# A change to a kernel

A Trainium2 kernel in raw Bass. Each change is traced through the code before it is run; then its result is given, and at the end why.

## The inputs

From the reference program:

~~~python
kernel_name = 'mk_metaformer_d1_conv_nchw128_r2_5d9802'
~~~

The reference program's inputs, by name, type and shape:

~~~text
x: float32 [4, 64, 32, 32]
L0_conv_wq: float32 [64, 64]
L0_conv_wk: float32 [64, 64]
L0_conv_wv: float32 [64, 64]
L0_conv_rel_x: float32 [4, 7]
L0_conv_rel_y: float32 [4, 7]
L0_ffn_ffn_w1: float32 [33, 19, 64, 256]
L0_ffn_ffn_b1: float32 [33, 19, 256]
L0_ffn_ffn_w2: float32 [33, 19, 256, 64]
L0_ffn_ffn_b2: float32 [33, 19, 64]
L0_ffn_wq: float32 [33, 19, 64, 64]
L0_ffn_wk: float32 [33, 19, 64, 64]
L0_ffn_wv: float32 [33, 19, 64, 64]
L0_ffn_wo: float32 [33, 19, 64, 64]
L0_ffn_attn_mask: bool [33, 19]
L0_ffn_ffn_mask: bool [33, 19]
~~~

## The kernel

This version passes the check below. Parts that the changes do not touch are left out, as marked.

~~~python
from contextlib import ExitStack
import concourse.bass as bass
from concourse import mybir
F32 = mybir.dt.float32
F32R = mybir.dt.float32r
I32 = mybir.dt.int32
U32 = mybir.dt.uint32
U8 = mybir.dt.uint8
ALU = mybir.AluOpType
ACT = mybir.ActivationFunctionType
X = mybir.AxisListType.X
P = 128
C = 64
HH, WW = 32, 32
NPOS = HH * WW
COLS = 2 * NPOS
KS, PAD = 7, 3
HP, WP = HH + 2 * PAD, WW + 2 * PAD
BR, BC = 8, 16
KR, KC = BR + KS - 1, BC + KS - 1
NKEY = KR * KC
NCH, CH = 3, 103
NPAIR = 16
TX, TY = BC - 1 + 32, BR - 1 + 32
NBLK = NPOS // (BR * BC)
NB, NOPS, HID = 33, 19, 256
NTILE = 16
NT = 2 * NTILE
NKC = NPOS // P
SCALE = float(C) ** -0.5
LN_C_EPS, LN_T_EPS = 1e-6, 1e-5
GBANK = (2, 6, 6, 6)
QBANK, VBANK, BBANK = (0, 1, 7, 7), (4, 5, 7, 7), (2, 3, 6, 7)
W2COLS = 2 * C + 2 + 1
TWICE = ((0, 0), (1, 0), (0, 1), (1, 1))
def build(nc, x, w_q, w_k, w_v, bias_tables, key_onehot, masks, ident, mean_mat, spread_mat, iotas,
          step_masks, attn_pack, ffn_w1, ffn_pack, out):
    with ExitStack() as ctx:
        def sb(name, shape, dt=F32):
            return ctx.enter_context(nc.sbuf_tensor(name, shape, dt))
        def sem(name):
            return ctx.enter_context(nc.semaphore(name))
        ps = ctx.enter_context(nc.psum_tensor("ps", [P, 8, 512], F32))
        eye = sb("eye", [P, P])
        mean_w = sb("mean_w", [P, P + 2 * 32])
        centre_w = sb("centre_w", [P, P])
        spread_w = sb("spread_w", [P, 2, P])
        idle_in = sb("idle_in", [P, 512])
        masks_xy = sb("masks_xy", [P, BR * BC])
        onehot = sb("onehot", [P, NKEY])
        wqk_bd = sb("wqk_bd", [P, P])
        wq_nat = sb("wq_nat", [C, C])
        wk_nat = sb("wk_nat", [C, C])
        wv_bd = sb("wv_bd", [P, P])
        rel_tab = sb("rel_tab", [C, TX + TY])
        tabs = sb("tabs", [P, 2, TX + TY])
        osum = sb("osum", [P, COLS])
        eps_c = sb("eps_c", [P, 2])
        ones_c = sb("ones_c", [P, 1])
        spare = sb("spare", [P, 1])
        x2 = sb("x2", [P, 2, HH, WW])
        xc = sb("xc", [P, COLS])
        sq = sb("sq", [P, COLS])
        h2 = sb("h2", [P, COLS])
        arena = sb("arena", [P, 2 * 2 * NKC * 512])
        n_v = 2 * HP * WP
        q_map = arena[:, 0:COLS].rearrange("p (a x r c) -> p a x r c", a=2, x=2, c=BC)
        q_blk = arena[:, 0:COLS].rearrange("p (a n q) -> p a n q", a=2, q=BR * BC)
        b_map = arena[:, COLS:2 * COLS].rearrange("p (a n r c) -> p a n r c", a=2, r=BR, c=BC)
# ... lines 70 to 79 left out
        masks8 = sb("masks8", [NOPS, 2, NB], U8)
# ... lines 81 to 84 left out
        table = sb("table", [1, NOPS * (NB + 1)], I32)
# ... lines 86 to 95 left out
        vk = late[:, 0:COLS].rearrange("p (b c d) -> p b c d", b=2, d=P)
        pr = late[:, COLS:2 * COLS].rearrange("p (n k) -> p n k", n=2)
        h_pad = late[:, 0:n_v].rearrange("p (a h w) -> p a h w", a=2, w=WP)
        h_in = h_pad[:, :, PAD:PAD + HH, PAD:PAD + WW]
        w1d = sb("w1d", [P, HID])
        w2p = sb("w2p", [P, W2COLS])
        hid = [arena[:, t * COLS:t * COLS + COLS].rearrange("p (a b) -> p a b", a=4) for t in range(2)]
        next_steps = nc.dram_tensor("next_steps", (NOPS, NB + 1), I32, kind="Internal").ap()
        names = """x0_loaded x1_loaded eye_loaded w_loaded c_loaded m_loaded t_loaded mean_loaded s_loaded zeroed w_zeroed eps_set
            idle_set centre_ready centred centre_copied squared var_ready std_ready normed tab_ready tab_copied q_ready q_copied
            v_ready v_copied bias_ready bias_added v_staged scores_ready
            negmax_ready exp_done rinv_ready probs_ready probs_turned pt_copied v_turned
            vk_copied pv_done mixed spread_ready row_turned dve_step op_max decided passed
            info_read ffn_done table_ready table_spilled table_loaded
            inv_ready aw_loaded fw_loaded fold_ready fold_a fold_d g_ready g_high g_low
            vo_ready vo_copied s_ready s_negmax s_exp s_rinv s_prob s_turned s_pt s_pv
            h_ready twice_set twice_ready twice_high twice_low key_high key_twin key_low key_low_twin
            hid_ready relu_act relu_dve hid_down summed stored""".split()
        S = {n: sem(n) for n in names}
# ... lines 115 to 126 left out
            def sections():
                return eng.snap(n_att, min_val=0, max_val=NB) + eng.snap(n_ffn, min_val=0, max_val=NB)
# ... lines 129 to 143 left out
                def section(mask, work, done):
                    with eng.If(eng.snap(mask, min_val=0, max_val=2) > 0):
                        work(eng.snap(n_att, min_val=0, max_val=NB),
                             eng.snap(n_ffn, min_val=0, max_val=NB),
                             eng.snap(event, min_val=0, max_val=NB),
                             eng.snap(eng.snap(step, min_val=0, max_val=NB - 1) * NOPS
                                      + eng.snap(op, min_val=0, max_val=NOPS - 1)))
                        eng.reg_add(done, done, 1)
# ... lines 152 to 155 left out
            def run(attention, feed_forward):
                eng.reg_mov(last, step)
                with eng.Fori(step, NB, stride):
                    run_event(attention, feed_forward)
                    eng.reg_alu(stride, step, last, op=ALU.subtract)
                    eng.reg_mov(last, step)
            return load_next, run, sections
        @block.sync
        def _(sp):
            sp.dma_start(mean_w[:], mean_mat).then_inc(S["mean_loaded"], 16)
            sp.dma_start(x2[0:C, 0], x_parts[0][0]).then_inc(S["x0_loaded"], 16)
            sp.dma_start(x2[0:C, 1], x_parts[1][0]).then_inc(S["x1_loaded"], 16)
            for r in range(2):
                for odd in range(2):
                    sp.dma_start(spread_w[C * r:C * r + C, odd, :],
                                 spread_mat[C * r:C * r + C, 2 * (2 * r + odd), :]).then_inc(S["s_loaded"], 16)
            sp.wait_ge(S["w_zeroed"], 1)
            for h in range(2):
                sp.dma_start(wv_bd[C * h:C * h + C, C * h:C * h + C], w_v).then_inc(S["w_loaded"], 16)
            sp.dma_start(masks_xy[:], masks).then_inc(S["c_loaded"], 16)
            sp.dma_start(onehot[:], key_onehot).then_inc(S["c_loaded"], 16)
            sp.wait_ge(S["table_ready"], 1)
            sp.dma_start(next_steps, ahead_i[:]).then_inc(S["table_spilled"], 16)
            sp.wait_ge(S["table_spilled"], 16)
            sp.dma_start(table[:], next_steps.rearrange("p n -> (p n)").unsqueeze(0)
                         ).then_inc(S["table_loaded"], 16)
            def attention(a, f, ev, row):
                sp.wait_ge(S["fold_d"], a + 1)
                sp.dma_start(wa[:], attn_pack[bass.ds(row, 1)].rearrange("o c k d -> (o c) k d")
                             ).then_inc(S["aw_loaded"], 16)
            def feed_forward(a, f, ev, row):
                sp.wait_ge(S["ffn_done"], f + 1)
                for h in range(2):
                    sp.dma_start(w1d[C * h:C * h + C, :],
                                 ffn_w1[bass.ds(row, 1)].rearrange("o c k -> (o c) k")
                                 ).then_inc(S["fw_loaded"], 16)
                sp.dma_start(w2p[:], ffn_pack[bass.ds(row, 1)].rearrange("o p k -> (o p) k")
                             ).then_inc(S["fw_loaded"], 16)
            load_next, run, sections = routing(sp)
# ... lines 195 to 197 left out
            for j in range(4):
                sp.wait_ge(S["summed"], base + j + 1)
                sp.sem_inc(S["passed"], 1)
                for h in range(2):
                    sp.dma_start(o_parts[j // 2][h][:, (j % 2) * 512:(j % 2) * 512 + 512],
                                 osum[C * h:C * h + C, j * 512:j * 512 + 512]).then_inc(S["stored"], 16)
            sp.wait_ge(S["stored"], 16 * 8)
        @block.gpsimd
        def _(pool):
            nc.gpsimd.memset(ones_c[:], 1.0)
            nc.gpsimd.memset(wv_bd[:], 0.0)
            nc.gpsimd.memset(tabs[:], 0.0)
            nc.gpsimd.memset(wqk_bd[:], 0.0).then_inc(S["w_zeroed"], 1)
            nc.gpsimd.memset(h_pad[:], 0.0)
            nc.gpsimd.memset(v_pad[:], 0.0)
            nc.gpsimd.memset(v_st[:], 0.0)
            nc.gpsimd.memset(prob[:], 0.0)
            nc.gpsimd.memset(qk_bd[:], 0.0)
            nc.gpsimd.memset(vo_bd[:], 0.0).then_inc(S["zeroed"], 1)
            for p in range(NPAIR):
                b2, hb, xb = p // 8, p % 8 // 2, p % 2
                pool.wait_ge(S["v_copied"], 2 * b2 + (1 if hb == 0 else 2))
                if p >= 2:
                    pool.wait_ge(S["v_turned"], p - 1)
                src = v_pad[:, b2:b2 + 1, BR * hb:BR * hb + KR, BC * xb:BC * xb + KC]
                nc.gpsimd.tensor_tensor(
                    v_st[:, xb, 0:NKEY].rearrange("p (a r c) -> p a r c", a=1, c=KC), src,
                    ones_c[:].unsqueeze(2).unsqueeze(3).broadcast_to([P, 1, KR, KC]), ALU.mult
                    ).then_inc(S["v_staged"], 1)
            def add_up(j):
                s = slice(j * 512, j * 512 + 512)
                nc.gpsimd.tensor_tensor(osum[:, s], x2f[:, s], h2[:, s], ALU.add
                                        ).then_inc(S["summed"], 1)
            pool.wait_ge(S["h_ready"], 4)
            for j in range(4):
                add_up(j)
        @block.tensor
        def _(pe):
            def centre(j):
                nc.tensor.matmul(ps[:, j, :], centre_w[:], x2f[:, j * 512:j * 512 + 512],
                                 start=True, stop=True).then_inc(S["centred"], 1)
            def variance(k, j):
                pe.wait_ge(S["squared"], 4 * k + j + 1)
                if j >= 2:
                    pe.wait_ge(S["h_ready" if k else "normed"], j - 1)
                for s in range(4):
                    mm = nc.tensor.matmul(ps[32 * s:32 * s + 32, 4 + 2 * (j % 2), 0:P], mean_w[:, P:P + 32],
                                          sq[:, j * 512 + P * s:j * 512 + P * s + P], start=True, stop=True)
                mm.then_inc(S["var_ready"], 1)
            def spread(k, j):
                pe.wait_ge(S["inv_ready"], 4 * k + j + 1)
                for odd in range(2):
                    for r in range(2):
                        mm = nc.tensor.matmul(ps[:, 4 + 2 * (j % 2) + r, P * odd:P * odd + P],
                                              spread_w[C * r:C * r + C, odd, :],
                                              sq[C * r:C * r + C, j * 512:j * 512 + P], start=True, stop=True)
                mm.then_inc(S["spread_ready"], 1)
            pe.wait_ge(S["idle_set"], 1)
            for i in range(3):
                nc.tensor.matmul(ps[:, 6, :], idle_in[:, 0:P], idle_in[:], start=True, stop=True)
            pe.wait_ge(S["t_loaded"], 48)
            for h in range(2):
                nc.tensor.matmul(ps[C * h:C * h + C, 7, 0:TX + TY], wq_nat[:], rel_tab[:],
                                 start=True, stop=True)
            for h in range(2):
                mm = nc.tensor.matmul(ps[C * h:C * h + C, 7, P:P + C], wq_nat[:], wk_nat[:],
                                      start=True, stop=True)
            mm.then_inc(S["tab_ready"], 1)
            for i in range(2):
                nc.tensor.matmul(ps[:, 6, :], idle_in[:, 0:P], idle_in[:], start=True, stop=True)
            def queries(j):
                pe.wait_ge(S["normed"], j + 1)
                r0 = 16 * (j % 2)
                nc.tensor.matmul(ps[:, QBANK[j], :], wqk_bd[:], h_in[:, j // 2, r0:r0 + 16, :],
                                 start=True, stop=True).then_inc(S["q_ready"], 1)
            def values(j):
                pe.wait_ge(S["normed"], 3)
                r0 = 16 * (j % 2)
                nc.tensor.matmul(ps[:, VBANK[j], :], wv_bd[:], h_in[:, j // 2, r0:r0 + 16, :],
                                 start=True, stop=True).then_inc(S["v_ready"], 1)
            def biases(a, half):
                pe.wait_ge(S["normed"], 2 + 2 * a)
                bank = BBANK[2 * a + half]
                by_row = ps[:, bank, :].rearrange("p (x n r c) -> p x n r c", x=2, n=4, r=BR)
                by_col = ps[:, bank, :].rearrange("p (x r c) -> p x r c", x=2, c=8)
                rows = h_in[:, a].rearrange("p (n r) (x c) -> p x n r c", r=BR, x=2)
                cols = h_in[:, a].rearrange("p r (x c) -> p x r c", x=2)
                for i in range(8):
                    c = 8 * half + i
                    for h in range(2):
                        nc.tensor.matmul(by_col[C * h:C * h + 32, :, :, i],
                                         tabs[:, h, BC - 1 - c:BC - 1 - c + 32], cols[:, :, :, c],
                                         start=True, stop=True)
                        mm = nc.tensor.matmul(by_row[C * h + 32:C * h + C, :, :, i, :],
                                              tabs[:, h, TX + BR - 1 - i:TX + BR - 1 - i + 32],
                                              rows[:, :, :, i, 8 * half:8 * half + 8],
                                              start=True, stop=True)
                mm.then_inc(S["bias_ready"], 1)
            pe.wait_ge(S["centre_ready"], 1)
            pe.wait_ge(S["x0_loaded"], 32)
            centre(0)
            centre(1)
            variance(0, 0)
            pe.wait_ge(S["x1_loaded"], 32)
# ... lines 302 to 305 left out
            centre(3)
            pe.wait_ge(S["tab_copied"], 4)
            spread(0, 1)
            variance(0, 2)
            pe.wait_ge(S["centre_copied"], 1)
            queries(0)
            variance(0, 3)
            pe.wait_ge(S["centre_copied"], 2)
            queries(1)
            spread(0, 2)
            pe.wait_ge(S["centre_copied"], 3)
            biases(0, 0)
            spread(0, 3)
            pe.wait_ge(S["centre_copied"], 4)
            biases(0, 1)
            def scores(p):
                a, hb, xb = p // 8, p % 8 // 2, p % 2
                blk = 4 * xb + hb
                if p >= 2:
                    pe.wait_ge(S["exp_done"], p - 1)
                for h in range(2):
                    nc.tensor.matmul(ps[:, 2 * xb + h, 0:NKEY], q_blk[C * h:C * h + C, a, blk, :],
                                     h_pad[C * h:C * h + C, a, BR * hb:BR * hb + KR, BC * xb:BC * xb + KC],
                                     start=True, stop=False)
                for h in range(2):
                    mm = nc.tensor.matmul(ps[:, 2 * xb + h, 0:NKEY], b_blk[C * h:C * h + C, a, blk, :],
                                          onehot[C * h:C * h + C, :], start=False, stop=True)
                mm.then_inc(S["scores_ready"], 1)
            def turn_values(p):
                pp = p % 2
                pe.wait_ge(S["v_staged"], p + 1)
                if p > 0:
                    pe.wait_ge(S["vk_copied"], p)
                for c in range(NCH):
                    mm = nc.tensor.transpose(ps[0:CH, 6, c * P:c * P + P],
                                             v_st[:, pp, c * CH:c * CH + CH], eye[:])
                mm.then_inc(S["v_turned"], 1)
            def turn_probs(p):
# ... lines 344 to 352 left out
            def mix(p):
# ... lines 354 to 358 left out
                for c in range(NCH):
                    for h in range(2):
                        mm = nc.tensor.matmul(ps[C * h:C * h + C, 7, 0:P],
                                              v_key[0:CH, pp, c, C * h:C * h + C],
                                              prob_t[0:CH, pp, h, c, :],
                                              start=(c == 0), stop=(c == NCH - 1))
                mm.then_inc(S["pv_done"], 1)
            pe.wait_ge(S["w_loaded"], 32)
            values(0)
            pe.wait_ge(S["c_loaded"], 32)
            pe.wait_ge(S["q_copied"], 2)
            pe.wait_ge(S["bias_added"], 2)
            scores(0)
            scores(1)
            values(1)
            biases(1, 0)
            pe.wait_ge(S["v_copied"], 2)
            turn_probs(0)
            biases(1, 1)
# ... lines 378 to 387 left out
            for p in range(2, NPAIR - 2):
# ... lines 389 to 395 left out
                if p == 6:
                    pe.wait_ge(S["q_copied"], 4)
                scores(p + 2)
                turn_values(p + 1)
                if p in (2, 3):
                    pe.wait_ge(S["q_copied"], p + 1)
                if p in (4, 5):
                    pe.wait_ge(S["v_copied"], p - 1)
                mix(p)
            def turn_row(bank, src=h2):
                nc.tensor.transpose(ps[0:1, bank, 0:P], src[:, 0:1], eye[:]).then_inc(S["row_turned"], 1)
            turn_probs(14)
            turn_row(1, x2f)
# ... lines 409 to 428 left out
            def attention(a, f, ev, row):
# ... lines 430 to 440 left out
                def twice(c, bank):
                    for h in range(2):
                        mm = nc.tensor.matmul(ps[:, bank + h, :], twice_w[C * h:C * h + C, :],
                                              h2[C * h:C * h + C, c * 512:c * 512 + 512],
                                              start=True, stop=True)
                    mm.then_inc(S["twice_ready"], 1)
                def queries(b2, c):
                    if b2 == 1:
                        pe.wait_ge(S["g_low"], 8 * a + 4 + 2 * c)
                    s0 = b2 * NPOS + c * 512
                    nc.tensor.matmul(ps[:, GBANK[2 * b2 + c], :], qk_bd[:], h2[:, s0:s0 + 512],
                                     start=True, stop=True).then_inc(S["g_ready"], 1)
                def values(b2, cs, bank):
                    for i, c in enumerate(cs):
                        s0 = b2 * NPOS + c * P
                        mm = nc.tensor.matmul(ps[:, bank + i // 4, (i % 4) * P:(i % 4) * P + P],
                                              h2[:, s0:s0 + P], vo_bd[:], start=True, stop=True)
                    mm.then_inc(S["vo_ready"], 1)
# ... lines 459 to 578 left out
        def _(act):
            def load_table(func):
                nc.scalar.activation(spare[:, 0:1], eps_c[:, 0:1], func)
            def square(k, j):
                act.wait_ge(S["centred"], 4 * k + j + 1)
                nc.scalar.activation(sq[:, j * 512:j * 512 + 512], ps[:, j, :],
                                     ACT.Square).then_inc(S["squared"], 1)
                nc.scalar.copy(xc[:, j * 512:j * 512 + 512], ps[:, j, :]).then_inc(S["centre_copied"], 1)
            def root(k, j):
                act.wait_ge(S["var_ready"], 4 * k + j + 1)
                nc.scalar.activation(sq[:, j * 512:j * 512 + P], ps[:, 4 + 2 * (j % 2), 0:P], ACT.Sqrt,
                                     bias=eps_c[:, k:k + 1]).then_inc(S["std_ready"], 1)
            act.dma_start(wq_nat[:], w_q).then_inc(S["t_loaded"], 16)
            act.dma_start(wk_nat[:], w_k).then_inc(S["t_loaded"], 16)
            act.dma_start(rel_tab[:], bias_tables).then_inc(S["t_loaded"], 16)
            act.dma_start(eye[:], ident).then_inc(S["eye_loaded"], 16)
            act.dma_start(x2[C:P, 0], x_parts[0][1]).then_inc(S["x0_loaded"], 16)
            act.dma_start(masks8[:], step_masks).then_inc(S["m_loaded"], 16)
            act.dma_start(iota[:], iotas).then_inc(S["m_loaded"], 16)
            act.dma_start(x2[C:P, 1], x_parts[1][1]).then_inc(S["x1_loaded"], 16)
            act.wait_ge(S["eps_set"], 1)
            load_table(ACT.Sqrt)
            act.wait_ge(S["w_zeroed"], 1)
            act.wait_ge(S["tab_ready"], 1)
            for h in range(2):
                nc.scalar.copy(tabs[C * h:C * h + C, h, :], ps[C * h:C * h + C, 7, 0:TX + TY]
                               ).then_inc(S["tab_copied"], 1)
                nc.scalar.copy(wqk_bd[C * h:C * h + C, C * h:C * h + C], ps[C * h:C * h + C, 7, P:P + C]
                               ).then_inc(S["tab_copied"], 1)
            square(0, 0)
            square(0, 1)
            root(0, 0)
            square(0, 2)
            root(0, 1)
            square(0, 3)
            root(0, 2)
            root(0, 3)
            load_table(ACT.Exp)
            def copy_queries(j):
                act.wait_ge(S["q_ready"], j + 1)
                r0 = 16 * (j % 2)
                nc.scalar.copy(q_map[:, j // 2, :, r0:r0 + 16, :].rearrange("p x r c -> p r x c"),
                               ps[:, QBANK[j], :].rearrange("p (r x c) -> p r x c", x=2, c=BC)
                               ).then_inc(S["q_copied"], 1)
            def copy_projected(j):
                act.wait_ge(S["v_ready"], j + 1)
                r0 = PAD + 16 * (j % 2)
                nc.scalar.copy(v_pad[:, j // 2, r0:r0 + 16, PAD:PAD + WW],
                               ps[:, VBANK[j], :].rearrange("p (r w) -> p r w", w=WW)
                               ).then_inc(S["v_copied"], 1)
            def exps(p):
# ... lines 630 to 633 left out
                for h in range(2):
                    ins = nc.scalar.activation(prob[:, pp, h, 0:NKEY], ps[:, 2 * pp + h, 0:NKEY],
                                               ACT.Exp, bias=negmax[:, pp, h:h + 1],
                                               accum_out=rowsum[:, pp, h:h + 1])
                ins.then_inc(S["exp_done"], 1)
            def copy_turned(p):
                pp = p % 2
                act.wait_ge(S["probs_turned"], p + 1)
                if p >= 2:
                    act.wait_ge(S["pv_done"], p - 1)
                for h in range(2):
                    ins = nc.scalar.copy(prob_t[0:CH, pp, h, :, :],
                                         ps[0:CH, 4 + h, 0:NCH * P].rearrange("p (c q) -> p c q", c=NCH))
                ins.then_inc(S["pt_copied"], 1)
            copy_queries(0)
            copy_queries(1)
# ... lines 650 to 675 left out
            def attention(a, f, ev, row):
                base = act.snap(NT * a)
                def twice_high(c, h, bank):
                    act.wait_ge(S["twice_ready"], 2 * a + c + 1)
                    nc.scalar.copy(h_st[:, 0, h, 0, c * 512:c * 512 + 512], ps[:, bank + h, :]
                                   ).then_inc(S["twice_high"], 1)
                def query_high(b2, c, h):
                    act.wait_ge(S["g_ready"], 4 * a + 2 * b2 + c + 1)
                    nc.scalar.copy(g_st[C * h:C * h + C, b2, h, c * 512:c * 512 + 512],
                                   ps[C * h:C * h + C, GBANK[2 * b2 + c], :]
                                   ).then_inc(S["g_high"], 1)
                def copy_values(i, b2, c0, bank, banks):
                    act.wait_ge(S["vo_ready"], 3 * a + i + 1)
                    nc.scalar.copy(vk[:, b2, c0:c0 + 4 * banks, :],
                                   ps[:, bank:bank + banks, :].rearrange("p b (c d) -> p (b c) d", c=4)
                                   ).then_inc(S["vo_copied"], 1)
                def exps(n):
                    act.wait_ge(S["s_negmax"], base + n + 1)
                    if n >= 2:
                        act.wait_ge(S["s_turned"], base + n - 1)
                    nc.scalar.activation(pr[:, n % 2, :], ps[:, 2 * (n % 2):2 * (n % 2) + 2, :],
                                         ACT.Exp, bias=negmax[:, 0, n % 2:n % 2 + 1],
                                         accum_out=rowsum[:, 0, n % 2:n % 2 + 1]
                                         ).then_inc(S["s_exp"], 1)
                def key_high(c, h):
                    rows, s0 = slice(C * h, C * h + C), c * 512
                    nc.scalar.copy(h_st[rows, 1, h, 0, s0:s0 + 512], h2[rows, NPOS + s0:NPOS + s0 + 512]
                                   ).then_inc(S["key_high"], 1)
                def key_low_twin(c, h):
                    s = slice(c * 512, c * 512 + 512)
                    act.wait_ge(S["key_low"], 4 * a + 2 * c + h + 1)
                    nc.scalar.copy(h_st[C * (1 - h):C * (1 - h) + C, 1, h, 1, s],
                                   h_f[C * h:C * h + C, 1, h, 1, s]).then_inc(S["key_low_twin"], 1)
                act.wait_ge(S["fold_ready"], a + 1)
                for h in range(2):
                    ins = nc.scalar.mul(qk_bd[C * h:C * h + C, C * h:C * h + C],
                                        ps[C * h:C * h + C, 2, 0:C], SCALE)
                ins.then_inc(S["fold_a"], 1)
                twice_high(0, 0, 4)
                query_high(0, 0, 0)
# ... lines 716 to 745 left out
                def relu(t, i):
                    c = i ^ (t // 2)
                    act.wait_ge(S["hid_ready"], 8 * f + 2 * t + i + 1)
                    if t >= 2:
                        act.wait_ge(S["hid_down"], 4 * f + t - 1)
                    nc.scalar.activation(hid[t % 2][:, c, :], ps[:, 4 * (t % 2) + c, :], ACT.Relu,
                                         bias=w2p[:, 2 * C + c:2 * C + c + 1]).then_inc(S["relu_act"], 1)
                def store(t):
                    act.wait_ge(S["hid_down"], 4 * f + t + 1)
                    act.wait_ge(S["summed"], 4)
                    nc.scalar.activation(h2[:, t * 512:t * 512 + 512], ps[:, 4 * (t % 2) + t // 2, :],
                                         ACT.Identity, bias=w2p[:, 2 * C + 2:2 * C + 3]
                                         ).then_inc(S["h_ready"], 1)
# ... lines 759 to 766 left out
        def _(dve):
            nc.vector.memset(idle_in[:], 0.0).then_inc(S["idle_set"], 1)
            nc.vector.memset(eps_c[:, 0:1], LN_C_EPS)
            nc.vector.memset(eps_c[:, 1:2], LN_T_EPS).then_inc(S["eps_set"], 1)
            dve.sem_inc(S["fold_d"], 1)
            dve.sem_inc(S["ffn_done"], 1)
            dve.wait_ge(S["mean_loaded"], 16)
            dve.wait_ge(S["eye_loaded"], 16)
            nc.vector.tensor_tensor(centre_w[:], eye[:], mean_w[:, 0:P], ALU.subtract).then_inc(S["centre_ready"], 1)
            def make_table():
                steps = [0]
                def step(ins):
                    steps[0] += 1
                    ins.then_inc(S["dve_step"], 1)
                    dve.wait_ge(S["dve_step"], steps[0])
                dve.wait_ge(S["m_loaded"], 32)
                step(nc.vector.memset(ahead[:], 4.0 * NB))
                step(nc.vector.tensor_copy(kinds[:], masks8[:]))
                step(nc.vector.scalar_tensor_tensor(kinds[:, 0, :], kinds[:, 1, :], 2.0, kinds[:, 0, :],
                                                    ALU.mult, ALU.add))
                step(nc.vector.tensor_scalar(kinds[:, 1, :], kinds[:, 0, :], 0.0, 4.0 * NB,
                                             ALU.is_equal, ALU.mult))
                step(nc.vector.tensor_tensor(kinds[:, 0, :], kinds[:, 0, :], iota[:], ALU.add))
                step(nc.vector.tensor_tensor(ahead[:, 0, 0:NB], kinds[:, 0, :], kinds[:, 1, :], ALU.max))
                by, at = 1, 0
                while by < NB:
                    step(nc.vector.tensor_tensor(ahead[:, 1 - at, 0:NB], ahead[:, at, 0:NB],
                                                 ahead[:, at, by:by + NB], ALU.min))
                    by, at = 2 * by, 1 - at
                nc.vector.tensor_copy(ahead_i[:], ahead[:, at, 0:NB + 1]).then_inc(S["table_ready"], 1)
            def inverse(k, j):
                rstd = sq[:, j * 512:j * 512 + P]
                dve.wait_ge(S["std_ready"], 4 * k + j + 1)
                nc.vector.reciprocal(rstd, rstd).then_inc(S["inv_ready"], 1)
            def scale(k, j, done="normed"):
                at, bank = j * 512, 4 + 2 * (j % 2)
                dve.wait_ge(S["centre_copied"], 4 * k + j + 1)
                dve.wait_ge(S["spread_ready"], 4 * k + j + 1)
                if k == 0:
                    r0 = 16 * (j % 2)
                    dst = h_in[:, j // 2, r0:r0 + 16, :].rearrange("p (b r) w -> p b r w", b=2)
                else:
                    dst = h2[:, at:at + 512].rearrange("p (b r w) -> p b r w", b=2, w=WW)
                nc.vector.tensor_tensor(dst,
                                        xc[:, at:at + 512].rearrange("p (b r w) -> p b r w", b=2, w=WW),
                                        ps[:, bank:bank + 2, 0:256].rearrange("p b (r w) -> p b r w", w=WW),
                                        ALU.mult).then_inc(S[done], 1)
            make_table()
            dve.wait_ge(S["zeroed"], 1)
            inverse(0, 0)
            inverse(0, 1)
            scale(0, 0)
            scale(0, 1)
            inverse(0, 2)
            inverse(0, 3)
            scale(0, 2)
            scale(0, 3)
            dve.wait_ge(S["c_loaded"], 32)
            def add_bias(a, half):
                dve.wait_ge(S["bias_ready"], 2 * a + half + 1)
                cols = slice(8 * half, 8 * half + 8)
                nc.vector.tensor_tensor(
                    b_map[:, a, :, :, cols],
                    ps[:, BBANK[2 * a + half], :].rearrange("p (n r c) -> p n r c", r=BR, c=8),
                    masks_xy.rearrange("p (n r c) -> p n r c", n=1, r=BR)[:, :, :, cols]
                    .broadcast_to([P, NBLK, BR, 8]), ALU.add).then_inc(S["bias_added"], 1)
            add_bias(0, 0)
            add_bias(0, 1)
            for h in range(2):
                for at in range(2):
                    ins = nc.vector.tensor_copy(twice_w[C * h:C * h + C, C * at:C * at + C],
                                                eye[C * h:C * h + C, C * h:C * h + C])
            ins.then_inc(S["twice_set"], 1)
            def maxima(p):
                pp = p % 2
                dve.wait_ge(S["scores_ready"], p + 1)
                nc.vector.tensor_reduce(negmax[:, pp, :], ps[:, 2 * pp:2 * pp + 2, 0:NKEY], X, ALU.max,
                                        negate=True).then_inc(S["negmax_ready"], 1)
            def normalise(p):
                pp = p % 2
                dve.wait_ge(S["exp_done"], p + 1)
                nc.vector.reciprocal(rinv[:, pp, :], rowsum[:, pp, :]).then_inc(S["rinv_ready"], 1)
                dve.wait_ge(S["rinv_ready"], p + 1)
                for h in range(2):
                    ins = nc.vector.tensor_scalar(prob[:, pp, h, 0:NKEY], prob[:, pp, h, 0:NKEY],
                                                  rinv[:, pp, h:h + 1], None, ALU.mult)
                ins.then_inc(S["probs_ready"], 1)
            def copy_values(p):
                pp = p % 2
                dve.wait_ge(S["v_turned"], p + 1)
                if p >= 2:
                    dve.wait_ge(S["pv_done"], p - 1)
                nc.vector.tensor_copy(v_key[0:CH, pp, :, :],
                                      ps[0:CH, 6, 0:NCH * P].rearrange("p (c d) -> p c d", c=NCH)
                                      ).then_inc(S["vk_copied"], 1)
            def add_mixed(p):
                b2, hb, xb = p // 8, p % 8 // 2, p % 2
                dve.wait_ge(S["pv_done"], p + 1)
                win = x2[:, b2:b2 + 1, BR * hb:BR * hb + BR, BC * xb:BC * xb + BC]
                nc.vector.tensor_tensor(win, win,
                                        ps[:, 7, 0:P].rearrange("p (a r c) -> p a r c", a=1, c=BC),
                                        ALU.add).then_inc(S["mixed"], 1)
# ... lines 869 to 907 left out
            def attention(a, f, ev, row):
                base = dve.snap(NT * a)
                chunks = dve.snap(4 * dve.snap(a + f))
                def twice_low(c, h, bank):
                    s = slice(c * 512, c * 512 + 512)
                    dve.wait_ge(S["twice_high"], 4 * a + TWICE.index((c, h)) + 1)
                    nc.vector.tensor_tensor(h_st[:, 0, h, 1, s], ps[:, bank + h, :], h_f[:, 0, h, 0, s],
                                            ALU.subtract).then_inc(S["twice_low"], 1)
                def query_low(b2, c, h):
                    dve.wait_ge(S["g_high"], 8 * a + 4 * b2 + 2 * c + h + 1)
                    s = slice(c * 512, c * 512 + 512)
                    nc.vector.tensor_tensor(g_st[C * (1 - h):C * (1 - h) + C, b2, h, s],
                                            ps[C * h:C * h + C, GBANK[2 * b2 + c], :],
                                            g_f[C * h:C * h + C, b2, h, s], ALU.subtract
                                            ).then_inc(S["g_low"], 1)
                def maxima(n):
                    dve.wait_ge(S["s_ready"], base + n + 1)
                    nc.vector.tensor_reduce(negmax[:, 0, n % 2:n % 2 + 1],
                                            ps[:, 2 * (n % 2):2 * (n % 2) + 2, :],
                                            mybir.AxisListType.XY, ALU.max, negate=True
                                            ).then_inc(S["s_negmax"], 1)
                def normalise(n):
                    dve.wait_ge(S["s_exp"], base + n + 1)
                    nc.vector.reciprocal(rinv[:, 0, n % 2:n % 2 + 1], rowsum[:, 0, n % 2:n % 2 + 1]
                                         ).then_inc(S["s_rinv"], 1)
                    dve.wait_ge(S["s_rinv"], base + n + 1)
                    nc.vector.tensor_scalar(pr[:, n % 2, :], pr[:, n % 2, :],
                                            rinv[:, 0, n % 2:n % 2 + 1], None, ALU.mult
                                            ).then_inc(S["s_prob"], 1)
                def split_key(c, h):
                    rows, s0 = slice(C * h, C * h + C), c * 512
                    s, cols = slice(s0, s0 + 512), slice(NPOS + s0, NPOS + s0 + 512)
                    nc.vector.tensor_copy(h_st[C * (1 - h):C * (1 - h) + C, 1, h, 0, s], h2[rows, cols]
                                          ).then_inc(S["key_twin"], 1)
                    dve.wait_ge(S["key_high"], 4 * a + 2 * c + h + 1)
                    nc.vector.tensor_tensor(h_st[rows, 1, h, 1, s], h2[rows, cols],
                                            h_f[rows, 1, h, 0, s], ALU.subtract).then_inc(S["key_low"], 1)
                def store(g):
                    s = slice(g * 512, g * 512 + 512)
                    dve.wait_ge(S["s_pv"], 4 * a + g + 1)
                    dve.wait_ge(S["summed"], 4)
                    nc.vector.tensor_copy(h2[:, s], ps[:, 7, :]).then_inc(S["h_ready"], 1)
                    dve.wait_ge(S["h_ready"], chunks + 5 + g)
                    nc.vector.tensor_tensor(osum[:, s], h2[:, s], x2f[:, s], ALU.add).then_inc(S["summed"], 1)
                dve.wait_ge(S["fold_ready"], a + 1)
                for h in range(2):
                    ins = nc.vector.tensor_copy(vo_bd[C * h:C * h + C, C * h:C * h + C],
                                                ps[C * h:C * h + C, 3, 0:C])
                ins.then_inc(S["fold_d"], 1)
                twice_low(0, 0, 4)
                query_low(0, 0, 0)
# ... lines 959 to 986 left out
            def feed_forward(a, f, ev, row):
                chunks = dve.snap(4 * dve.snap(a + f))
                dve.wait_ge(S["fw_loaded"], 48 * (f + 1))
                def relu(t, i):
                    c = i ^ (t // 2)
                    dve.wait_ge(S["hid_ready"], 8 * f + 2 * t + i + 1)
                    if t >= 2:
                        dve.wait_ge(S["hid_down"], 4 * f + t - 1)
                    nc.vector.tensor_scalar(hid[t % 2][:, 2 + c, :], ps[:, 4 * (t % 2) + 2 + c, :],
                                            w2p[:, 2 * C + c:2 * C + c + 1], 0.0, ALU.add, ALU.max
                                            ).then_inc(S["relu_dve"], 1)
                def add_up(t):
                    s = slice(t * 512, t * 512 + 512)
                    dve.wait_ge(S["h_ready"], chunks + 5 + t)
                    nc.vector.tensor_tensor(osum[:, s], h2[:, s], x2f[:, s], ALU.add).then_inc(S["summed"], 1)
# ... lines 1002 to 1005 left out
                        decide(a + f + 1, 6, ev)
                    if t > 0:
                        add_up(t - 1)
                dve.wait_ge(S["h_ready"], chunks + 8)
                dve.sem_inc(S["ffn_done"], 1)
                add_up(3)
            run(attention, feed_forward)
def constants():
    import numpy as np
    key_onehot = np.zeros((P, KR, KC), np.float32)
    masks = np.zeros((P, BR, BC), np.float32)
    for h in range(2):
        for k in range(KC):
            key_onehot[C * h + k, :, k] = 1.0
            for c in range(BC):
                masks[C * h + k, :, c] = 0.0 if 0 <= k - c < KS else -1e30
        for k in range(KR):
            key_onehot[C * h + 32 + k, k, :] = 1.0
            for r in range(BR):
                masks[C * h + 32 + k, r, :] = 0.0 if 0 <= k - r < KS else -1e30
    key_onehot, masks = key_onehot.reshape(P, NKEY), masks.reshape(P, BR * BC)
    ident = np.eye(P, dtype=np.float32)
    mean_mat = np.zeros((P, P + 2 * 32), np.float32)
    spread_mat = np.zeros((P, 8, P), np.float32)
    for h in range(2):
        rows = slice(C * h, C * h + C)
        mean_mat[rows, rows] = 1.0 / C
        for slot in range(2):
            at = P + 32 * slot + 16 * slot + 8 * h
            mean_mat[rows, at:at + 8] = 1.0 / C
            for j in range(4):
                spread_mat[32 * j + 16 * slot + 8 * h, 2 * j + slot, rows] = 1.0
    iotas = np.tile(4.0 * np.arange(NB, dtype=np.float32), (NOPS, 1))
    return key_onehot, masks, ident, mean_mat, spread_mat, iotas
def kernel(x, L0_conv_wq, L0_conv_wk, L0_conv_wv, L0_conv_rel_x, L0_conv_rel_y,
           L0_ffn_ffn_w1, L0_ffn_ffn_b1, L0_ffn_ffn_w2, L0_ffn_ffn_b2,
           L0_ffn_wq, L0_ffn_wk, L0_ffn_wv, L0_ffn_wo, L0_ffn_attn_mask, L0_ffn_ffn_mask):
    import numpy as np
    import concourse.bacc as bacc
    from concourse.bass_utils import run_bass_kernel_spmd
    x = np.ascontiguousarray(x)
    wq, wk, wv = (np.asarray(w) for w in (L0_conv_wq, L0_conv_wk, L0_conv_wv))
    rel_x, rel_y = np.asarray(L0_conv_rel_x), np.asarray(L0_conv_rel_y)
    tables = np.zeros((C, TX + TY), np.float32)
    half = rel_x.shape[0]
    for c in range(C):
        d = c % (2 * half)
        at = BC - 1 if d < half else TX + BR - 1
        tables[c, at:at + KS] = rel_x[d] if d < half else rel_y[d - half]
    n = NB * NOPS
    flat = lambda w: np.asarray(w).reshape((n,) + np.asarray(w).shape[2:])
    turned = lambda w: flat(w).transpose(0, 2, 1)
    attn_pack = np.ascontiguousarray(np.stack(
        [turned(L0_ffn_wq), turned(L0_ffn_wk), turned(L0_ffn_wv), flat(L0_ffn_wo)], axis=2))
    w2 = flat(L0_ffn_ffn_w2).reshape(n, 2, P, C).transpose(0, 2, 1, 3).reshape(n, P, 2 * C)
    b1 = flat(L0_ffn_ffn_b1).reshape(n, 2, P).transpose(0, 2, 1)
    b2 = np.concatenate([flat(L0_ffn_ffn_b2)] * 2, axis=1)[:, :, None]
    ffn_pack = np.ascontiguousarray(np.concatenate([w2, b1, b2], axis=2))
    key_onehot, masks, ident, mean_mat, spread_mat, iotas = constants()
    arrays = {
        "x": x,
        "w_q": np.ascontiguousarray(wq),
        "w_k": np.ascontiguousarray(wk),
        "w_v": np.ascontiguousarray(wv.T),
        "bias_tables": tables,
        "key_onehot": key_onehot, "masks": masks, "ident": ident, "mean_mat": mean_mat, "spread_mat": spread_mat,
        "iotas": iotas,
        "step_masks": np.ascontiguousarray(np.stack([np.asarray(L0_ffn_attn_mask).T,
                                                     np.asarray(L0_ffn_ffn_mask).T], axis=1)),
        "attn_pack": attn_pack,
        "ffn_w1": np.ascontiguousarray(flat(L0_ffn_ffn_w1)),
        "ffn_pack": ffn_pack,
    }
    nc = bacc.Bacc("TRN2", target_bir_lowering=False, num_devices=1)
    handles = {k: nc.dram_tensor(f"in_{k}", a.shape, mybir.dt.from_np(a.dtype), kind="ExternalInput").ap()
               for k, a in arrays.items()}
    out = nc.dram_tensor("out", x.shape, F32, kind="ExternalOutput").ap()
    build(nc, out=out, **handles)
    r = run_bass_kernel_spmd(nc, [{f"in_{k}": a for k, a in arrays.items()}], core_ids=[0])
    return r.results[0]["out"]
~~~

## The check

Each version is built for the chip and then run in the instruction-level simulator with its race detector on. The run must end, and the outputs must be finite and agree with the reference within bounds. A version can fail by a data race, a semaphore race, a deadlock, NaN or inf, wrong values, a read of memory that it has not written, or a refusal by the build. The simulator fills memory that was never written with NaN and refuses most reads of bytes that still belong to an earlier tile.

## Change 1, to the kernel above

~~~diff
--- before.py
+++ after.py
@@ -21,7 +21,8 @@
 NKEY = KR * KC
 NCH, CH = 3, 103
 NPAIR = 16
-TX, TY = BC - 1 + 32, BR - 1 + 32
+XROW, YROW = 64, 96
+TX, TY = 32 + KC - 1, 32 + KR - 1
 NBLK = NPOS // (BR * BC)
 NB, NOPS, HID = 33, 19, 256
 NTILE = 16
@@ -33,8 +34,8 @@
 QBANK, VBANK, BBANK = (0, 1, 7, 7), (4, 5, 7, 7), (2, 3, 6, 7)
 W2COLS = 2 * C + 2 + 1
 TWICE = ((0, 0), (1, 0), (0, 1), (1, 1))
-def build(nc, x, w_q, w_k, w_v, bias_tables, key_onehot, masks, ident, mean_mat, spread_mat, iotas,
-          step_masks, attn_pack, ffn_w1, ffn_pack, out):
+def build(nc, x, w_qk, w_q, w_v, bias_tables, key_onehot, masks, ident, mean_mat, spread_mat, iotas,
+          attn_mask, ffn_mask, attn_pack, ffn_w1, ffn_pack, out):
     with ExitStack() as ctx:
         def sb(name, shape, dt=F32):
             return ctx.enter_context(nc.sbuf_tensor(name, shape, dt))
@@ -46,8 +47,10 @@
         centre_w = sb("centre_w", [P, P])
         spread_w = sb("spread_w", [P, 2, P])
         idle_in = sb("idle_in", [P, 512])
+        masks_in = sb("masks_in", [P, WW])
         masks_xy = sb("masks_xy", [P, BR * BC])
-        onehot = sb("onehot", [P, NKEY])
+        onehot = sb("onehot", [P, KR, WP])
+        wqk = sb("wqk", [C, P])
         wqk_bd = sb("wqk_bd", [P, P])
         wq_nat = sb("wq_nat", [C, C])
         wk_nat = sb("wk_nat", [C, C])
@@ -102,7 +105,7 @@
         hid = [arena[:, t * COLS:t * COLS + COLS].rearrange("p (a b) -> p a b", a=4) for t in range(2)]
         next_steps = nc.dram_tensor("next_steps", (NOPS, NB + 1), I32, kind="Internal").ap()
         names = """x0_loaded x1_loaded eye_loaded w_loaded c_loaded m_loaded t_loaded mean_loaded s_loaded zeroed w_zeroed eps_set
-            idle_set centre_ready centred centre_copied squared var_ready std_ready normed tab_ready tab_copied q_ready q_copied
+            idle_set centre_ready centred centre_copied squared var_ready std_ready normed wk_turned wk_copied tab_ready tab_copied masks_set k_loaded q_ready q_copied
             v_ready v_copied bias_ready bias_added v_staged scores_ready
             negmax_ready exp_done rinv_ready probs_ready probs_turned pt_copied v_turned
             vk_copied pv_done mixed spread_ready row_turned dve_step op_max decided passed
@@ -172,8 +175,12 @@
             sp.wait_ge(S["w_zeroed"], 1)
             for h in range(2):
                 sp.dma_start(wv_bd[C * h:C * h + C, C * h:C * h + C], w_v).then_inc(S["w_loaded"], 16)
-            sp.dma_start(masks_xy[:], masks).then_inc(S["c_loaded"], 16)
-            sp.dma_start(onehot[:], key_onehot).then_inc(S["c_loaded"], 16)
+            for h in range(2):
+                for y in range(2):
+                    sp.dma_start(masks_in[C * h + 32 * y:C * h + 32 * y + 32, :],
+                                 masks[C * y:C * y + 32, :]).then_inc(S["c_loaded"], 16)
+            for h in range(2):
+                sp.dma_start(onehot[C * h:C * h + C], key_onehot[:, 0:KR, :]).then_inc(S["k_loaded"], 16)
             sp.wait_ge(S["table_ready"], 1)
             sp.dma_start(next_steps, ahead_i[:]).then_inc(S["table_spilled"], 16)
             sp.wait_ge(S["table_spilled"], 16)
@@ -214,6 +221,15 @@
             nc.gpsimd.memset(prob[:], 0.0)
             nc.gpsimd.memset(qk_bd[:], 0.0)
             nc.gpsimd.memset(vo_bd[:], 0.0).then_inc(S["zeroed"], 1)
+            pool.wait_ge(S["c_loaded"], 64)
+            for h in range(2):
+                for y in range(2):
+                    rows = slice(C * h + 32 * y, C * h + 32 * y + 32)
+                    src = masks_in[rows, 0:BR].unsqueeze(2) if y else masks_in[rows, 0:BC].unsqueeze(1)
+                    ins = nc.gpsimd.tensor_tensor(
+                        masks_xy[rows, :].rearrange("p (r c) -> p r c", c=BC), src.broadcast_to([32, BR, BC]),
+                        ones_c[rows, :].unsqueeze(2).broadcast_to([32, BR, BC]), ALU.mult)
+            ins.then_inc(S["masks_set"], 1)
             for p in range(NPAIR):
                 b2, hb, xb = p // 8, p % 8 // 2, p % 2
                 pool.wait_ge(S["v_copied"], 2 * b2 + (1 if hb == 0 else 2))
@@ -256,15 +272,16 @@
             for i in range(3):
                 nc.tensor.matmul(ps[:, 6, :], idle_in[:, 0:P], idle_in[:], start=True, stop=True)
             pe.wait_ge(S["t_loaded"], 48)
+            pe.wait_ge(S["eye_loaded"], 16)
+            nc.tensor.transpose(ps[0:C, 5, 0:C], wqk[:, C:P], eye[0:C, 0:C]).then_inc(S["wk_turned"], 1)
             for h in range(2):
                 nc.tensor.matmul(ps[C * h:C * h + C, 7, 0:TX + TY], wq_nat[:], rel_tab[:],
                                  start=True, stop=True)
+            pe.wait_ge(S["wk_copied"], 1)
             for h in range(2):
                 mm = nc.tensor.matmul(ps[C * h:C * h + C, 7, P:P + C], wq_nat[:], wk_nat[:],
                                       start=True, stop=True)
             mm.then_inc(S["tab_ready"], 1)
-            for i in range(2):
-                nc.tensor.matmul(ps[:, 6, :], idle_in[:, 0:P], idle_in[:], start=True, stop=True)
             def queries(j):
                 pe.wait_ge(S["normed"], j + 1)
                 r0 = 16 * (j % 2)
@@ -286,10 +303,10 @@
                     c = 8 * half + i
                     for h in range(2):
                         nc.tensor.matmul(by_col[C * h:C * h + 32, :, :, i],
-                                         tabs[:, h, BC - 1 - c:BC - 1 - c + 32], cols[:, :, :, c],
+                                         tabs[:, h, (-c) % KC:(-c) % KC + 32], cols[:, :, :, c],
                                          start=True, stop=True)
                         mm = nc.tensor.matmul(by_row[C * h + 32:C * h + C, :, :, i, :],
-                                              tabs[:, h, TX + BR - 1 - i:TX + BR - 1 - i + 32],
+                                              tabs[:, h, TX + (-i) % KR:TX + (-i) % KR + 32],
                                               rows[:, :, :, i, 8 * half:8 * half + 8],
                                               start=True, stop=True)
                 mm.then_inc(S["bias_ready"], 1)
@@ -329,7 +346,7 @@
                                      start=True, stop=False)
                 for h in range(2):
                     mm = nc.tensor.matmul(ps[:, 2 * xb + h, 0:NKEY], b_blk[C * h:C * h + C, a, blk, :],
-                                          onehot[C * h:C * h + C, :], start=False, stop=True)
+                                          onehot[C * h:C * h + C, :, 0:KC], start=False, stop=True)
                 mm.then_inc(S["scores_ready"], 1)
             def turn_values(p):
                 pp = p % 2
@@ -365,7 +382,7 @@
                 mm.then_inc(S["pv_done"], 1)
             pe.wait_ge(S["w_loaded"], 32)
             values(0)
-            pe.wait_ge(S["c_loaded"], 32)
+            pe.wait_ge(S["k_loaded"], 32)
             pe.wait_ge(S["q_copied"], 2)
             pe.wait_ge(S["bias_added"], 2)
             scores(0)
@@ -589,16 +606,19 @@
                 nc.scalar.activation(sq[:, j * 512:j * 512 + P], ps[:, 4 + 2 * (j % 2), 0:P], ACT.Sqrt,
                                      bias=eps_c[:, k:k + 1]).then_inc(S["std_ready"], 1)
             act.dma_start(wq_nat[:], w_q).then_inc(S["t_loaded"], 16)
-            act.dma_start(wk_nat[:], w_k).then_inc(S["t_loaded"], 16)
+            act.dma_start(wqk[:], w_qk).then_inc(S["t_loaded"], 16)
             act.dma_start(rel_tab[:], bias_tables).then_inc(S["t_loaded"], 16)
             act.dma_start(eye[:], ident).then_inc(S["eye_loaded"], 16)
             act.dma_start(x2[C:P, 0], x_parts[0][1]).then_inc(S["x0_loaded"], 16)
-            act.dma_start(masks8[:], step_masks).then_inc(S["m_loaded"], 16)
+            act.dma_start(masks8[:, 0, :], attn_mask).then_inc(S["m_loaded"], 16)
+            act.dma_start(masks8[:, 1, :], ffn_mask).then_inc(S["m_loaded"], 16)
             act.dma_start(iota[:], iotas).then_inc(S["m_loaded"], 16)
             act.dma_start(x2[C:P, 1], x_parts[1][1]).then_inc(S["x1_loaded"], 16)
             act.wait_ge(S["eps_set"], 1)
             load_table(ACT.Sqrt)
             act.wait_ge(S["w_zeroed"], 1)
+            act.wait_ge(S["wk_turned"], 1)
+            nc.scalar.copy(wk_nat[:], ps[0:C, 5, 0:C]).then_inc(S["wk_copied"], 1)
             act.wait_ge(S["tab_ready"], 1)
             for h in range(2):
                 nc.scalar.copy(tabs[C * h:C * h + C, h, :], ps[C * h:C * h + C, 7, 0:TX + TY]
@@ -779,7 +799,7 @@
                     steps[0] += 1
                     ins.then_inc(S["dve_step"], 1)
                     dve.wait_ge(S["dve_step"], steps[0])
-                dve.wait_ge(S["m_loaded"], 32)
+                dve.wait_ge(S["m_loaded"], 48)
                 step(nc.vector.memset(ahead[:], 4.0 * NB))
                 step(nc.vector.tensor_copy(kinds[:], masks8[:]))
                 step(nc.vector.scalar_tensor_tensor(kinds[:, 0, :], kinds[:, 1, :], 2.0, kinds[:, 0, :],
@@ -821,7 +841,7 @@
             inverse(0, 3)
             scale(0, 2)
             scale(0, 3)
-            dve.wait_ge(S["c_loaded"], 32)
+            dve.wait_ge(S["masks_set"], 1)
             def add_bias(a, half):
                 dve.wait_ge(S["bias_ready"], 2 * a + half + 1)
                 cols = slice(8 * half, 8 * half + 8)
@@ -1012,18 +1032,19 @@
             run(attention, feed_forward)
 def constants():
     import numpy as np
-    key_onehot = np.zeros((P, KR, KC), np.float32)
-    masks = np.zeros((P, BR, BC), np.float32)
+    key_onehot = np.zeros((C, HP, WP), np.float32)
+    for r in range(KC):
+        key_onehot[r, :, r::KC] = 1.0
+    for r in range(KR):
+        key_onehot[YROW - XROW + r, r::KR, :] = 1.0
+    masks = np.zeros((P, WW), np.float32)
     for h in range(2):
-        for k in range(KC):
-            key_onehot[C * h + k, :, k] = 1.0
-            for c in range(BC):
-                masks[C * h + k, :, c] = 0.0 if 0 <= k - c < KS else -1e30
-        for k in range(KR):
-            key_onehot[C * h + 32 + k, k, :] = 1.0
-            for r in range(BR):
-                masks[C * h + 32 + k, r, :] = 0.0 if 0 <= k - r < KS else -1e30
-    key_onehot, masks = key_onehot.reshape(P, NKEY), masks.reshape(P, BR * BC)
+        for r in range(KC):
+            for w in range(WW):
+                masks[32 * h + r, w] = 0.0 if (r - w) % KC < KS else -1e30
+        for r in range(KR):
+            for y in range(HH):
+                masks[C + 32 * h + r, y] = 0.0 if (r - y) % KR < KS else -1e30
     ident = np.eye(P, dtype=np.float32)
     mean_mat = np.zeros((P, P + 2 * 32), np.float32)
     spread_mat = np.zeros((P, 8, P), np.float32)
@@ -1050,8 +1071,10 @@
     half = rel_x.shape[0]
     for c in range(C):
         d = c % (2 * half)
-        at = BC - 1 if d < half else TX + BR - 1
-        tables[c, at:at + KS] = rel_x[d] if d < half else rel_y[d - half]
+        table, rel, period, length, at = ((0, rel_x, KC, TX, 0) if d < half else (1, rel_y, KR, TY, TX))
+        for t in range(length):
+            if t % period < KS:
+                tables[c, at + t] = rel[d % half, t % period]
     n = NB * NOPS
     flat = lambda w: np.asarray(w).reshape((n,) + np.asarray(w).shape[2:])
     turned = lambda w: flat(w).transpose(0, 2, 1)
@@ -1064,14 +1087,14 @@
     key_onehot, masks, ident, mean_mat, spread_mat, iotas = constants()
     arrays = {
         "x": x,
+        "w_qk": np.ascontiguousarray(np.concatenate([wq.T, wk.T], axis=1)),
         "w_q": np.ascontiguousarray(wq),
-        "w_k": np.ascontiguousarray(wk),
         "w_v": np.ascontiguousarray(wv.T),
         "bias_tables": tables,
         "key_onehot": key_onehot, "masks": masks, "ident": ident, "mean_mat": mean_mat, "spread_mat": spread_mat,
         "iotas": iotas,
-        "step_masks": np.ascontiguousarray(np.stack([np.asarray(L0_ffn_attn_mask).T,
-                                                     np.asarray(L0_ffn_ffn_mask).T], axis=1)),
+        "attn_mask": np.ascontiguousarray(np.asarray(L0_ffn_attn_mask).T),
+        "ffn_mask": np.ascontiguousarray(np.asarray(L0_ffn_ffn_mask).T),
         "attn_pack": attn_pack,
         "ffn_w1": np.ascontiguousarray(flat(L0_ffn_ffn_w1)),
         "ffn_pack": ffn_pack,
~~~

### Trace

1. Hunks in order.
- Constants: XROW=64, YROW=96; TX=32+22-1=53, TY=32+14-1=45, sum 98 (was 86). Sizes `rel_tab`, `tabs`, bank 7 columns.
- Signature: `w_qk`, `attn_mask`, `ffn_mask`.
- New `masks_in` [128,32], `wqk` [64,128]; `onehot` becomes [128,14,38].
- New semaphores wk_turned, wk_copied, masks_set, k_loaded.
- SP: four DMAs into `masks_in` on c_loaded, two into `onehot` on k_loaded.
- Pool: waits c_loaded 64, builds `masks_xy` from `masks_in` and `ones_c`, increments masks_set.
- PE: transpose into bank 5, wait wk_copied, two idle matmuls removed.
- `biases`: modular `tabs` windows. `scores`: `onehot[..., 0:KC]`. PE waits k_loaded 32.
- ACT: loads `wqk`, two mask DMAs, copies bank 5 to `wk_nat`.
- DVE: m_loaded 48; masks_set replaces c_loaded.
- Host: new `key_onehot`, `masks`, `tables`, arrays.

2. Do the DMA counts match their waits? c_loaded: 4×16=64, Pool waits 64. k_loaded: 2×16=32, PE waits 32. m_loaded: 3×16=48, DVE waits 48. t_loaded: `wq_nat`, `wqk`, `rel_tab` give 48, PE waits 48. Each wait is the full sum, so no partial count meets it. Printed c_loaded waits on PE and DVE are both replaced. `masks8[:, 0, :]` is [19,33] uint8, matching the transposed mask; both halves are written before `tensor_copy(kinds[:], masks8[:])`.

3. Is the `wk_nat` chain ordered and correct? The transpose waits t_loaded 48 and eye_loaded 16. ACT issues those DMAs before any wait of its own. ACT then waits eps_set, w_zeroed, wk_turned 1, copies `ps[0:C, 5, 0:C]`, increments wk_copied; PE waits wk_copied 1 before the `wk_nat` matmuls; ACT waits tab_ready afterwards. No cycle. `wqk[:, C:P]` is wk.T; transposed gives wk, the old `wk_nat`. Operands are fp32, 64 partitions from 0 on both, output 64 columns in one bank. While ACT reads bank 5, PE writes only bank 7. Later PE writes to bank 5 (`spread(0,0)`, r=1) follow the wk_copied wait in PE order.

4. Bank 7 and the removed matmuls. Table columns 0:98 stay below the wqk columns 128:192. The removed idle matmuls carried no wait and no increment, and wrote bank 6, which nothing reads until `variance` rewrites it.

5. `biases` windows, x table: start (-c)%22. c=0: 0:32; c=1: 21:53; c=8: 14:46; c=15: 7:39. Largest end 53=TX. Output row k takes t=start+k, t%22=(k-c)%22, value rel[k-c] for 0≤k-c<7 as before. Could a negative k-c wrap below 7? Minimum k-c=-15 gives 7, not below KS. Rows k=22..31 now hold finite periodic values, but `key_onehot` rows 22..31 are zero. The y table: i=0: 53:85; i=1: 66:98; i=7: 60:92; minimum k-i=-7 gives 7. Rows 14..31 meet zero rows 46..63. The scores are unchanged.

6. Host `onehot` and masks. `key_onehot[r, :, r::KC]` restricted to columns 0:22 is one at column r; row 32+r restricted to rows 0:14 is one at row r. The moving operand [64,14,22] has 308 elements = NKEY, strided like the `h_pad` operand beside it. Mask DMA: y=0 takes `masks[0:32]` (x mask, column w), y=1 takes `masks[64:96]` (y mask), landing at partitions 0, 32, 64, 96. x rows broadcast `0:BC` over r; y rows broadcast `0:BR` over c. The modular condition equals the old one by the same minimum of 7. All 128 partitions of `masks_in` and `masks_xy` are written. DVE reads `masks_xy` after masks_set 1, which sits on the last of four Pool instructions.

7. New Pool block, neighbours on the same engine. Operands are SBUF only, both inputs and output on the same 32 partitions. `masks_in` is covered by c_loaded 64. The second input is `ones_c[rows, :]`, written by `nc.gpsimd.memset(ones_c[:], 1.0)`, the first Pool instruction, which has no increment. What orders the new read after that write? The only Pool wait in between is `pool.wait_ge(S["c_loaded"], 64)`.
- SP executes `sp.wait_ge(S["w_zeroed"], 1)` before issuing the `masks_in` DMAs.
- w_zeroed sits on `memset(wqk_bd[:], 0.0)`, the fourth Pool instruction, after the `ones_c` memset.
- The Trainium skill, GPSIMD Engine Reference, states that each core serves its own 16 partitions, starts an instruction after finishing its share of the previous one, and that completion needs all eight cores done with writes landed. So completion of the fourth memset covers the first.
- Chain: `ones_c` memset, w_zeroed, SP wait, DMAs, c_loaded 64, Pool wait, read. The read is also by the core that wrote those partitions. The page's cross-core warning does not apply.

8. Can the new Pool wait deadlock? c_loaded needs SP past w_zeroed, given earlier by Pool; SP's next wait (table_ready) comes after the mask and onehot DMAs. `zeroed` is incremented before the Pool wait, so DVE's `wait_ge(S["zeroed"], 1)` is free. masks_set needs nothing from DVE or PE. The `v_staged` loop follows and waits on v_copied, which comes later from ACT. DVE passes masks_set, `add_bias` gives bias_added, PE proceeds to `scores(0)`.

9. Does a single increment cover four writes? masks_set is on h=1, y=1 (partitions 96..127); earlier instructions write partitions 0..95. The same page says an instruction completes only when all eight cores signal, idle cores sending a dummy request, and each core works in order. Cores 0..5 therefore signal the fourth only after their earlier shares. The memsets with `zeroed` rest on that same in-order property.

10. Space. Growth per partition: `masks_in` 128 B, `wqk` 512 B, `onehot` 14×38×4=2128 against 1232 (+896), `rel_tab` +48, `tabs` +96: 1680 B. Allocation lines are left out, so the total cannot be formed. Four more semaphores bring the list to 72. The bodies of routing, mix, turn_probs, attention and feed_forward are partly left out; the diff does not touch them.

11. Weighing. All counts are full sums, the windows stay in bounds, values equal the old ones, and no wait cycle appears. The riskiest new access is the Pool read of `ones_c`, closed through `sp.wait_ge(S["w_zeroed"], 1)` and `pool.wait_ge(S["c_loaded"], 64)`; next is DVE's read of `masks_xy`, closed by `dve.wait_ge(S["masks_set"], 1)`. The remaining risks are a refusal over space or a broadcast operand, then a reported race on those Pool accesses; none is shown by a printed line. The version is expected to pass.

Verdict before the run: it passes the check (chance of passing: 80 in 100).

### Result

The version failed with a data race.

~~~text
RaceCondition: Serialization hazard (Pool instruction with Q7 core 2 writing SBUF partitions 32-47 then Pool instruction with Q7 core 0 writing SBUF partitions 32-47): the earlier instruction is Pool instruction #14 and engine Pool is only synchronized with Pool instructions through #8 when the current instruction issues; two Q7 cores both reading, or both writing, the same 16 SBUF partitions at the same time can corrupt data and hang the Pool engine (seen on trn2 hardware). Make the Pool engine wait for the earlier instruction's completion before it issues the current one.
Earlier instruction:
I-257 :  PL Memset out=[dt.float32@vo_bd_set:[[128, 128], [1, 128]]] mode=Const constant=0  update:S[zeroed]++1
Current instruction:
I-260 :  PL TensorTensor out=[dt.float32@masks_xy_set+4096:[[128, 32], [1, 128]]] in=[dt.float32@masks_in_set+1024:[[32, 32], [1, 8], [0, 16]], dt.float32@ones_c_set+32:[[1, 32], [0, 8], [0, 16]]] op=AluOpType.mult 
~~~

## Trying a fix

The message names two Pool writers of partitions 32-47. The earlier one, #14 (I-257), is the 128-partition memset of `vo_bd`, where core 2 serves 32-47. The current one, I-260, writes `masks_xy` from offset 4096 = 32×128: the h=0, y=1 product. Cores are counted from its start partition 32, so core 0 serves 32-47. Pool is known complete only through #8, the `wqk_bd` memset: `w_zeroed`, SP's wait, the mask DMAs, `c_loaded`. Step 7 closed only the `ones_c` read. The change's 32-row products set this off; Pool must wait on `zeroed` first. The same slip follows: the first `v_st` product covers all partitions with unshifted cores, and `v_copied` does not depend on `masks_set`. Pool needs that wait too. Among the four products, partitions are disjoint.

~~~diff
--- before.py
+++ after.py
@@ -222,4 +222,5 @@
             nc.gpsimd.memset(qk_bd[:], 0.0)
             nc.gpsimd.memset(vo_bd[:], 0.0).then_inc(S["zeroed"], 1)
+            pool.wait_ge(S["zeroed"], 1)
             pool.wait_ge(S["c_loaded"], 64)
             for h in range(2):
@@ -231,4 +232,5 @@
                         ones_c[rows, :].unsqueeze(2).broadcast_to([32, BR, BC]), ALU.mult)
             ins.then_inc(S["masks_set"], 1)
+            pool.wait_ge(S["masks_set"], 1)
             for p in range(NPAIR):
                 b2, hb, xb = p // 8, p % 8 // 2, p % 2
~~~

The `zeroed` wait covers Pool through #14 before the shifted products, and the `masks_set` wait covers all four before the `v_st` loop returns to full-width core numbering. Both increments come from instructions issued just before, so neither wait can close a cycle, and no count or space total changes. What remains is a fault later in the run that the early stop hid, such as one in a left-out consumer of the altered layout; the traced values give no sign of one. Chance of passing: 88 in 100.

The patched version passed the check.

The run confirms that the reported overlap is gone with Pool waiting on `zeroed`; the patched version was not run on a chip. The patch cures the fault and keeps the change. It gives up overlap between the memsets, the mask products and the first `v_st` product. The `masks_set` wait was not tested alone. "`v_copied` does not depend on `masks_set`" rests partly on left-out ACT lines, though PE issues `values(0)` before waiting on `bias_added`.

## Why change 1 failed

The rule comes from the message: two Q7 cores must not both read, or both write, the same 16 partitions at once, whatever the tensor. Before the change the memsets needed no wait under this rule, among themselves or before the later printed Pool instructions, since those all span 128 partitions and each partition keeps its core. The message reports corruption and hangs from this overlap on trn2 hardware; no chip run of this version is shown.

The trace in hindsight. Step 7 went wrong: "The read is also by the core that wrote those partitions. The page's cross-core warning does not apply." It took a fixed mapping to hold for an instruction starting at partition 32, and it looked only at shared bytes (`ones_c`, `masks_in`). Its chain to `w_zeroed` was right, but it did not note where the chain ends: six memsets, `h_pad` to `vo_bd`, stay unawaited. The printed code shows the slices, with `rows` starting at 32, 64 and 96, and shows no Pool wait on `zeroed`, which the patched version adds.

Step 9's "Cores 0..5" rests on the same mapping; counted from each operand's start partition, cores 0 and 1 serve all four instructions. Its conclusion that `masks_set` covers all four writes still holds, since those cores work in order. Step 10's "72" semaphores is a miscount: the list grows from 85 to 89. Step 11 repeats the miss: it names the `ones_c` read as the riskiest Pool access and overlooks overlapping writes to different tensors.

To carry over. When a change gives GpSimd compute instructions different start partitions, count the cores from each start partition. Where different cores would both read, or both write, the same 16 partitions, in any tensor, check that Pool waits for the completion of the earlier instruction before it issues the later one. Check this both on entering the slices and on returning to full-width instructions. A core that reads bytes another core wrote needs that wait as well. Follow each wait back to the last Pool instruction it really covers.
